# A change to a kernel

A Trainium2 kernel in Tile. Each change is traced through the code before it is run; then its result is given, and at the end why.

## The reference

~~~python
import numpy as np
import jax
import jax.numpy as jnp
def _softmax(x, axis=-1):
    return jax.nn.softmax(x, axis=axis)
def _gelu(x):
    return jax.nn.gelu(x, approximate=True)
def _silu(x):
    return jax.nn.silu(x)
def _sigmoid(x):
    return jax.nn.sigmoid(x)
def _layernorm(x, axis=-1, eps=1e-05):
    m = jnp.mean(x, axis=axis, keepdims=True)
    v = jnp.var(x, axis=axis, keepdims=True)
    return (x - m) / jnp.sqrt(v + eps)
def _scatter_add(tgt, idx, src, axis=0):
    return tgt.at[idx].add(src)
def _segment_sum(src, seg, n):
    return jax.ops.segment_sum(src, seg, n)
kernel_name = 'mk_flamingo_gated_d1_seqx_r4_6940cc'
def setup_inputs(seed: int=0):
    np.random.seed(seed)
    _w = jnp.asarray
    def _rec_inputs():
        import jax
        import jax.numpy as jnp
        _rk = jax.random.key(seed)
        x = -0.0002928 + 1 * jax.random.normal(jax.random.fold_in(_rk, 1), (64, 128, 256), jnp.float32)
        _lenS = 128 - jax.random.randint(jax.random.fold_in(_rk, 7), (64,), 0, max(1, 128 // 4) + 1, jnp.int32)
        _lenS2 = 128 - jax.random.randint(jax.random.fold_in(_rk, 8), (64,), 0, max(1, 128 // 4) + 1, jnp.int32)
        _ctx_1024P = jax.random.normal(jax.random.fold_in(_rk, 11), (64, 16, 256), jnp.float32)
        _ctx_1024c = jax.random.dirichlet(jax.random.fold_in(_rk, 511), 0.3 * jnp.ones((16,), jnp.float32), (64, 128))
        _ctx_1024t = jnp.einsum('bsk,bkd->bsd', _ctx_1024c, _ctx_1024P)
        _ctx_1024t = _ctx_1024t * jax.lax.rsqrt(jnp.mean(jnp.square(_ctx_1024t)) + 1e-12) * 0.953939
        ctx_1024 = -1.39393e-06 + 0.999914 * (_ctx_1024t + 0.3 * jax.random.normal(jax.random.fold_in(_rk, 611), (64, 128, 256), jnp.float32))
        _validS = jnp.arange(128)[None, :] < _lenS[:, None]
        _validS2 = jnp.arange(128)[None, :] < _lenS2[:, None]
        _causal = jnp.tril(jnp.ones((128, 128), dtype=bool))
        mask_BxS2_ik0 = jnp.where(jnp.broadcast_to(_validS2[:, :], (64, 128)), 0, 1).astype(jnp.int32)
        _g = jax.random.normal(jax.random.fold_in(_rk, 9001), (2, 1), jnp.float32)
        _g = jnp.sign(_g) * jnp.maximum(jnp.abs(_g), 1.0) + (_g == 0) * 1.0
        g_xattn = _g[0]
        g_ffn = _g[1]
        return (x, ctx_1024, mask_BxS2_ik0, g_xattn, g_ffn)
    x, ctx_1024, mask_BxS2_ik0, g_xattn, g_ffn = _rec_inputs()
    def _L0_xattn_setup():
        import jax, jax.numpy as jnp
        import numpy as np
        NUM_HEADS = 16
        key = jax.random.key(seed)
        ks = jax.random.split(key, 10)
        B, S, D = (2, 512, 256)
        q = jax.random.normal(ks[0], (B, S, D), dtype=jnp.float32)
        k = jax.random.normal(ks[1], (B, S, D), dtype=jnp.float32)
        v = jax.random.normal(ks[2], (B, S, D), dtype=jnp.float32)
        mask = jax.random.randint(ks[3], (B, S), 0, 2, dtype=jnp.int32)
        scale = 0.02
        Wq = jax.random.normal(ks[4], (D, D), dtype=jnp.float32) * scale
        bq = jax.random.normal(ks[5], (D,), dtype=jnp.float32) * scale
        Wk = jax.random.normal(ks[6], (D, D), dtype=jnp.float32) * scale
        bk = jax.random.normal(ks[7], (D,), dtype=jnp.float32) * scale
        Wv = jax.random.normal(ks[8], (D, D), dtype=jnp.float32) * scale
        bv = jax.random.normal(ks[9], (D,), dtype=jnp.float32) * scale
        return {'q': q, 'k': k, 'v': v, 'mask': mask, 'Wq': Wq, 'bq': bq, 'Wk': Wk, 'bk': bk, 'Wv': Wv, 'bv': bv}
    _L0_xattn_all = _L0_xattn_setup()
    _L0_xattn_in = {k: v for k, v in _L0_xattn_all.items() if k in ('Wq', 'bq', 'Wk', 'bk', 'Wv', 'bv')}
    del _L0_xattn_all
    def _L0_ffn_setup():
        import jax, jax.numpy as jnp
        import numpy as np
        B, T, C, H, E = (4, 512, 256, 512, 8)
        CAPACITY_FACTOR = 1.0
        key = jax.random.key(seed)
        ks = jax.random.split(key, 5)
        scale = 0.02
        return {'x': jax.random.normal(ks[0], (B, T, C), dtype=jnp.float32), 'Wg': jax.random.normal(ks[1], (E, C), dtype=jnp.float32) * scale, 'W1': jax.random.normal(ks[2], (E, H, C), dtype=jnp.float32) * scale, 'W2': jax.random.normal(ks[3], (E, C, H), dtype=jnp.float32) * scale, 'W3': jax.random.normal(ks[4], (E, H, C), dtype=jnp.float32) * scale}
    _L0_ffn_all = _L0_ffn_setup()
    _L0_ffn_in = {k: v for k, v in _L0_ffn_all.items() if k in ('Wg', 'W1', 'W2', 'W3')}
    del _L0_ffn_all
    return {'x': x, 'ctx_1024': ctx_1024, 'mask_BxS2_ik0': mask_BxS2_ik0, 'g_xattn': g_xattn, 'g_ffn': g_ffn, 'L0_xattn_Wq': _L0_xattn_in['Wq'], 'L0_xattn_bq': _L0_xattn_in['bq'], 'L0_xattn_Wk': _L0_xattn_in['Wk'], 'L0_xattn_bk': _L0_xattn_in['bk'], 'L0_xattn_Wv': _L0_xattn_in['Wv'], 'L0_xattn_bv': _L0_xattn_in['bv'], 'L0_ffn_Wg': _L0_ffn_in['Wg'], 'L0_ffn_W1': _L0_ffn_in['W1'], 'L0_ffn_W2': _L0_ffn_in['W2'], 'L0_ffn_W3': _L0_ffn_in['W3']}
def reference(x, ctx_1024, mask_BxS2_ik0, g_xattn, g_ffn, L0_xattn_Wq, L0_xattn_bq, L0_xattn_Wk, L0_xattn_bk, L0_xattn_Wv, L0_xattn_bv, L0_ffn_Wg, L0_ffn_W1, L0_ffn_W2, L0_ffn_W3):
    import jax
    import jax.numpy as jnp
    def _L0_xattn_ref(q, k, v, mask, Wq, bq, Wk, bk, Wv, bv):
        import jax, jax.numpy as jnp
        import numpy as np
        NUM_HEADS = 16
        B, S, D = q.shape
        H = NUM_HEADS
        dh = D // H
        Qh = (q @ Wq + bq).reshape(B, S, H, dh)
        Kh = (k @ Wk + bk).reshape(B, S, H, dh)
        Vh = (v @ Wv + bv).reshape(B, S, H, dh)
        scores = jnp.einsum('bqhd,bkhd->bhqk', Qh, Kh) / jnp.sqrt(jnp.float32(10.0))
        scores = jnp.where(mask[:, None, None, :] == 0, jnp.float32(-1000000000.0), scores)
        probs = jax.nn.softmax(scores, axis=-1)
        out = jnp.einsum('bhqk,bkhd->bqhd', probs, Vh).reshape(B, S, D)
        return out
    def _L0_ffn_ref(x, Wg, W1, W2, W3):
        import jax, jax.numpy as jnp
        import numpy as np
        B, T, C, H, E = (4, 512, 256, 512, 8)
        CAPACITY_FACTOR = 1.0
        b, t, c = x.shape
        e = Wg.shape[0]
        n = b * t
        capacity = max(1, int(CAPACITY_FACTOR * n / e))
        x_flat = x.reshape(n, c)
        scores = (x_flat @ Wg.T).T
        top_vals, token_idx = jax.lax.top_k(scores, capacity)
        token_w = jax.nn.softmax(top_vals, axis=-1)
        xg = x_flat[token_idx]
        h = jax.nn.silu(jnp.einsum('eic,ehc->eih', xg, W1)) * jnp.einsum('eic,ehc->eih', xg, W3)
        y = jnp.einsum('eih,ech->eic', h, W2) * token_w[..., None]
        out = jnp.zeros_like(x_flat).at[token_idx.reshape(-1)].add(y.reshape(-1, c))
        return out.reshape(b, t, c)
    x = x + jnp.tanh(g_xattn[0]) * _L0_xattn_ref(_layernorm(x, axis=-1), ctx_1024, ctx_1024, mask_BxS2_ik0, L0_xattn_Wq, L0_xattn_bq, L0_xattn_Wk, L0_xattn_bk, L0_xattn_Wv, L0_xattn_bv)
    x = x + jnp.tanh(g_ffn[0]) * _L0_ffn_ref(_layernorm(x, axis=-1), L0_ffn_Wg, L0_ffn_W1, L0_ffn_W2, L0_ffn_W3)
    return x
_drawn_inputs = setup_inputs
def setup_inputs(seed=0):
    import zlib
    import numpy as np
    out = dict(_drawn_inputs(seed))
    spreads = {}
    factors = {'L0_xattn_Wq': 6.76,
     'L0_xattn_bq': 8.0,
     'L0_xattn_Wk': 6.787,
     'L0_xattn_bk': 8.0,
     'L0_xattn_bv': 3.638,
     'L0_ffn_Wg': 8.0,
     'L0_ffn_W1': 8.0,
     'L0_ffn_W2': 8.0,
     'L0_ffn_W3': 8.0}
    for name, (base, spread) in spreads.items():
        noise = np.random.default_rng([zlib.crc32(name.encode()), seed]).standard_normal(out[name].shape)
        drawn = base * np.exp(spread * noise) if base else spread * noise
        out[name] = jnp.asarray(drawn.astype(out[name].dtype))
    for name, factor in factors.items():
        out[name] = (out[name] * factor).astype(out[name].dtype)
    return out
~~~

## The kernel

This version passes the check below. Parts that the changes do not touch are left out, as marked.

~~~python
import math
from contextlib import ExitStack
import concourse.bass as bass
import concourse.tile as tile
from concourse import bass_isa, mybir
from concourse._compat import with_exitstack
from concourse.masks import make_identity
# ... lines 8 to 13 stand in the diff
AX = mybir.AxisListType
PSUM = bass.MemoryType.PSUM
DRAM = bass.MemoryType.DRAM
P = 128
B, S, D = 64, 128, 256
N = B * S
H, DH = 16, 16
E, HID = 8, 512
CAP = N // E
GB = 4
NG = B // GB
GT = GB * S
ROW = D + E
EPS = 1e-5
SCALE = 1.0 / math.sqrt(10.0)
FAR = 16384.0
@with_exitstack
def gated_xattn_moe_kernel(
    ctx: ExitStack,
    tc: tile.TileContext,
    x: bass.AP,
    ctxT: bass.AP,
    mask: bass.AP,
    g_xattn: bass.AP,
    g_ffn: bass.AP,
    wq: bass.AP,
    bq: bass.AP,
    wk: bass.AP,
    bk: bass.AP,
    wv: bass.AP,
    bv: bass.AP,
    wg: bass.AP,
# ... lines 46 to 48 left out
    consts: bass.AP,
    out: bass.AP,
):
    nc = tc.nc
# ... lines 53 to 80 stand in the diff
    nc.vector.memset(ones_bf, 1.0)
    before = cp.tile([P, P], F32, name="before")
    nc.gpsimd.memset(before, 1.0)
    nc.gpsimd.affine_select(
        out=before, in_=before, compare_op=ALU.is_gt, fill=0.0, base=0,
        pattern=[[1, P]], channel_multiplier=-1,
    )
    before_bf = cp.tile([P, P], BF16, name="before_bf")
# ... lines 89 to 96 stand in the diff
        w1_sb = wp.tile([P, 2, HID], F32, name="w1_sb", tag="w1")
        w3_sb = wp.tile([P, 2, HID], F32, name="w3_sb", tag="w3")
        w2_sb = wp.tile([P, HID // P, D], F32, name="w2_sb", tag="w2")
        nc.sync.dma_start(out=w1_sb, in_=w1[e])
# ... lines 101 to 103 left out
    def split_expert(e):
        pairs = []
        for i, t in enumerate(wts.pop(e)):
            h = wp.tile(list(t.shape), F32R, name=f"wh{i}", tag=f"wh{i}")
            l = wp.tile(list(t.shape), F32R, name=f"wl{i}", tag=f"wl{i}")
            for c in range(2):
                cs = slice(c * t.shape[1] // 2, (c + 1) * t.shape[1] // 2)
                nc.scalar.copy(h[:, cs], t[:, cs])
# ... lines 112 to 306 stand in the diff
    lo = cp.tile([P, E, B], BF16, name="lo")
    hi = cp.tile([P, E, B], BF16, name="hi")
    it8 = cp.tile([P, E], BF16, name="it8")
    it128w = cp.tile([P, P, 16], BF16, name="it128w")
    tile0 = cp.tile([P, B], BF16, name="tile0")
    part = cp.tile([P, 1], F32, name="part")
    with tc.tile_pool(name="sel", bufs=1) as sl, tc.tile_pool(
        name="sel2", bufs=2
    ) as sl2, tc.tile_pool(name="ps_sel", bufs=1, space=PSUM) as ps_sel, tc.tile_pool(
        name="ps_cnt", bufs=2, space=PSUM
    ) as ps_cnt:
# ... lines 318 to 321 left out
        nc.gpsimd.iota(tile0, pattern=[[P, B]], base=0, channel_multiplier=0,
# ... lines 323 to 325 left out
        carry = sl.tile([P, E, B], F32, name="carry")
        nc.gpsimd.memset(carry, 1.0)
        nc.gpsimd.memset(carry[:, :, 0:1], 0.0)
        def wide(t):
            return t.unsqueeze(2).to_broadcast([P, E, B])
        top = sl.tile([P, E], F32, name="top")
        nc.vector.tensor_reduce(top, scores, AX.X, ALU.max)
        gtop = sl.tile([P, E], F32, name="gtop")
        nc.gpsimd.partition_all_reduce(gtop, top, P, bass_isa.ReduceOp.max)
        ex = sl.tile([P, E, B], F32, name="ex")
        nc.vector.tensor_tensor(ex, scores, wide(gtop), ALU.subtract)
        nc.scalar.activation(ex, ex, AF.Exp)
        exT = sl.tile([P, B, E], F32, name="exT")
        nc.scalar.copy(exT, ex.rearrange("p e t -> p t e"))
        nc.sync.dma_start(
            out=table[:, D:ROW].rearrange("(t p) e -> p t e", p=P), in_=exT
        )
        def reached(thr):
            cmp = sl2.tile([P, E, B], F32, name="cmp", tag="cmp")
            nc.vector.tensor_tensor(cmp, scores, wide(thr), ALU.is_ge)
            own = sl2.tile([P, E], F32, name="own", tag="own")
            nc.vector.tensor_reduce(own, cmp, AX.X, ALU.add)
# ... lines 348 to 353 left out
        thr = sl.tile([P, E], I32, name="thr")
        nc.vector.tensor_scalar(thr, cnt, CAP - 0.5, -1.0, ALU.is_lt, ALU.mult)
        for bit in range(30, -1, -1):
            cand = sl2.tile([P, E], I32, name="cand", tag="cand")
            nc.vector.tensor_scalar(cand, thr, 1 << bit, None, ALU.bitwise_xor)
            cnt = reached(cand.bitcast(F32))
            flip = sl2.tile([P, E], I32, name="flip", tag="flip")
            nc.vector.tensor_scalar(
                flip, cnt, CAP - 0.5, float(1 << bit), ALU.is_ge, ALU.mult
# ... lines 363 to 365 left out
        above = sl.tile([P, E, B], BF16, name="above")
        nc.vector.tensor_tensor(above, scores, wide(thr_f), ALU.is_gt)
        on = sl.tile([P, E, B], BF16, name="on")
        nc.vector.tensor_tensor(on, scores, wide(thr_f), ALU.is_equal)
        def ranks(sel, name):
            flat = sel.rearrange("p e t -> p (e t)")
            own = ps_sel.tile([P, E * B], F32, name=f"own_{name}")
            nc.tensor.matmul(own, before_bf, flat, start=True, stop=True)
            tot = ps_sel.tile([P, E * B], F32, name=f"tot_{name}")
            nc.tensor.matmul(tot, ones_bf, flat, start=True, stop=True)
# ... lines 376 to 420 left out
    NT = CAP // P
    HT = NT // 2
    NH = HID // P
    HW = HT * P
    with tc.tile_pool(name="idx", bufs=2) as ip, tc.tile_pool(
        name="hot", bufs=2
    ) as op, tc.tile_pool(name="rows", bufs=2 * NT) as rp, tc.tile_pool(
        name="ffn", bufs=2
    ) as fp, tc.tile_pool(name="ybuf", bufs=4) as yp, tc.tile_pool(
        name="ps_idx", bufs=1, space=PSUM
    ) as ps_idx, tc.tile_pool(name="ps_x", bufs=1, space=PSUM) as ps_x, tc.tile_pool(
        name="ps_h", bufs=2, space=PSUM
    ) as ps_h, tc.tile_pool(name="ps_y", bufs=2, space=PSUM) as ps_y:
        def gather(e):
# ... lines 435 to 447 left out
            ps = ps_idx.tile([P, 2 * NT], F32, name="ps_i", tag="idx")
# ... lines 449 to 467 left out
            rows = []
# ... lines 469 to 476 left out
        def turn(rows, half):
            mine = rows[half * HT : (half + 1) * HT]
            xh = fp.tile([P, 2, HW], F32R, name="xh", tag="xh")
            xl = fp.tile([P, 2, HW], F32R, name="xl", tag="xl")
            for c in range(2):
                ps = ps_x.tile([P, HW], F32, name="ps_xt", tag="xt")
                for t in range(HT):
                    nc.tensor.transpose(
                        ps[:, t * P : (t + 1) * P], mine[t][:, c * P : (c + 1) * P], ident
                    )
                nc.scalar.copy(xh[:, c, :], ps)
                nc.vector.tensor_tensor(xl[:, c, :], ps, xh[:, c, :].bitcast(F32), ALU.subtract)
            return xh, xl
        def up(w, x2):
# ... lines 491 to 494 left out
            for k in range(NH):
                ks = slice(k * P, (k + 1) * P)
                p1 = ps_h.tile([P, HW], F32, name="p1", tag="p1")
                p3 = ps_h.tile([P, HW], F32, name="p3", tag="p3")
                for ps, wh, wl in ((p1, w1h, w1l), (p3, w3h, w3l)):
                    n = 0
                    for a, b in ((wh, xh), (wl, xh), (wh, xl)):
                        for c in range(2):
                            nc.tensor.matmul(
                                ps, a[:, c, ks], b[:, c, :], start=(n == 0), stop=(n == 5)
# ... lines 505 to 508 left out
                hf = fp.tile([P, HW], F32, name="hf", tag="hf")
                nc.vector.tensor_tensor(hf, act, p3, ALU.mult)
                nc.scalar.copy(hh[:, k, :], hf)
                nc.vector.tensor_tensor(hl[:, k, :], hf, hh[:, k, :].bitcast(F32), ALU.subtract)
            return hh, hl
        def down(e, half, idx, rows, w, h2):
            w2h, w2l = w[2]
            hh, hl = h2
            for t in range(HT):
                n = half * HT + t
                py = ps_y.tile([P, D], F32, name="py", tag="py")
# ... lines 520 to 527 left out
                y = yp.tile([P, D], F32, name="y", tag="y")
                nc.vector.tensor_scalar(
                    y, py, rows[n][:, D + e : D + e + 1], tg_over_z[:, e : e + 1],
                    ALU.mult, ALU.mult,
                )
                nc.gpsimd.indirect_dma_start(
                    out=out,
                    out_offset=bass.IndirectOffsetOnAxis(ap=idx[:, n : n + 1], axis=0),
                    in_=y, in_offset=None, compute_op=ALU.add,
# ... lines 537 to 540 left out
        for e in range(E):
            idx, rows = ready
            for half in range(2):
                x2 = turn(rows, half)
# ... lines 545 to 549 left out
                if pend is not None:
                    down(*pend)
                pend = (e, half, idx, rows, w, h2)
            if e + 1 < E:
# ... lines 554 to 568 stand in the diff
    import concourse.bacc as bacc
    from concourse.bass_utils import run_bass_kernel_spmd
    v = {k: np.asarray(a) for k, a in inputs.items()}
    def halves(a):
        return a.reshape(*a.shape[:-2], a.shape[-2] // P, P, a.shape[-1]).swapaxes(-3, -2)
    ctx = v["ctx_1024"].reshape(NG, GB, S, 2, P).transpose(0, 4, 3, 1, 2).reshape(NG, P, 2, GT)
    given = {
        "x": v["x"].reshape(N, D),
        "ctxT": ctx,
        "mask": v["mask_BxS2_ik0"].reshape(1, N),
# ... lines 579 to 587 stand in the diff
        "w1": halves(v["L0_ffn_W1"].swapaxes(1, 2)),
        "w2": halves(v["L0_ffn_W2"].swapaxes(1, 2)),
        "w3": halves(v["L0_ffn_W3"].swapaxes(1, 2)),
        "consts": _consts(np, ml_dtypes),
# ... lines 592 to 594 left out
    for name, a in given.items():
        a = np.ascontiguousarray(a)
        arrays[f"in_{name}"] = a
        args.append(
            nc.dram_tensor(
# ... lines 600 to 602 left out
    args.append(nc.dram_tensor("out_0", (N, D), F32, kind="ExternalOutput").ap())
# ... lines 604 to 606 left out
    return np.asarray(r.results[0]["out_0"]).reshape(B, S, D)
~~~

## The check

Each version is built for the chip and then run in the instruction-level simulator with its race detector on. The run must end, and the outputs must be finite and agree with the reference within bounds. A version can fail by a data race, a semaphore race, a deadlock, NaN or inf, wrong values, a read of memory that it has not written, or a refusal by the build. The simulator fills memory that was never written with NaN and refuses most reads of bytes that still belong to an earlier tile. Tile gives a tile its slot at its first write; tiles of one tag take their slots in the order in which the code first writes them, while other ready work may be reordered; a deadlock over slots is found when the kernel is built.

## Change 1, to the kernel above

~~~diff
--- before.py
+++ after.py
@@ -8,6 +8,7 @@
 F32 = mybir.dt.float32
 F32R = mybir.dt.float32r
 BF16 = mybir.dt.bfloat16
+F16 = mybir.dt.float16
 I32 = mybir.dt.int32
 AF = mybir.ActivationFunctionType
 ALU = mybir.AluOpType
@@ -53,28 +54,9 @@
     cp = ctx.enter_context(tc.tile_pool(name="const", bufs=1))
     dram = ctx.enter_context(tc.tile_pool(name="dram", bufs=1, space=DRAM))
     table = dram.tile([N, ROW], F32, name="table")
-    cst = cp.tile([P, 3], F32, name="cst")
-    nc.sync.dma_start(out=cst, in_=consts)
-    wq_sb = cp.tile([P, 2, D], F32, name="wq_sb")
-    wk_sb = cp.tile([P, 2, D], F32, name="wk_sb")
-    wv_sb = cp.tile([P, 2, D], F32, name="wv_sb")
-    for t, src in ((wq_sb, wq), (wk_sb, wk), (wv_sb, wv)):
-        nc.scalar.dma_start(out=t, in_=src.rearrange("(c p) d -> p c d", p=P))
-    wg_sb = cp.tile([P, 2, E], F32, name="wg_sb")
-    nc.scalar.dma_start(out=wg_sb, in_=wg)
-    bq_sb = cp.tile([P, 2], F32, name="bq_sb")
-    nc.scalar.dma_start(out=bq_sb, in_=bq)
-    bk_sb = cp.tile([P, 2], F32, name="bk_sb")
-    nc.scalar.dma_start(out=bk_sb, in_=bk)
-    bv_sb = cp.tile([P, D], F32, name="bv_sb")
-    nc.scalar.dma_start(out=bv_sb, in_=bv.to_broadcast([P, D]))
-    gates = cp.tile([P, 2], F32, name="gates")
-    nc.scalar.dma_start(out=gates[:, 0:1], in_=g_xattn.to_broadcast([P, 1]))
-    nc.scalar.dma_start(out=gates[:, 1:2], in_=g_ffn.to_broadcast([P, 1]))
-    tg = cp.tile([P, 2], F32, name="tg")
-    nc.scalar.activation(tg, gates, AF.Tanh)
     ident = cp.tile([P, P], F32, name="ident")
     make_identity(nc, ident)
+    tg = cp.tile([P, 2], F32, name="tg")
     ones = cp.tile([P, P], F32, name="ones")
     nc.vector.memset(ones, 1.0)
     ones_bf = cp.tile([P, P], BF16, name="ones_bf")
@@ -89,8 +71,6 @@
     nc.vector.tensor_copy(before_bf, before)
     neg_half = cp.tile([P, GB], F32, name="neg_half")
     nc.vector.memset(neg_half, -0.5)
-    bqs = cp.tile([P, 2], F32, name="bqs")
-    nc.vector.tensor_scalar(bqs, bq_sb, SCALE, None, ALU.mult)
     scores = cp.tile([P, E, B], F32, name="scores")
     wts = {}
     def load_expert(e):
@@ -112,195 +92,439 @@
                 nc.gpsimd.tensor_tensor(l[:, cs], t[:, cs], h[:, cs].bitcast(F32), ALU.subtract)
             pairs.append((h, l))
         return pairs
-    with tc.tile_pool(name="load", bufs=3) as lp, tc.tile_pool(
-        name="proj", bufs=2
-    ) as pp, tc.tile_pool(name="small", bufs=4) as sp, tc.tile_pool(
-        name="head", bufs=3
-    ) as hp, tc.tile_pool(name="ps_sc", bufs=2, space=PSUM) as ps_sc, tc.tile_pool(
-        name="ps_pt", bufs=2, space=PSUM
-    ) as ps_pt, tc.tile_pool(name="ps_mm", bufs=2, space=PSUM) as ps_mm:
-        def layernorm(dst, src):
+    with ExitStack() as ph1:
+        def pool(name, bufs, **kw):
+            return ph1.enter_context(tc.tile_pool(name=name, bufs=bufs, **kw))
+        c1 = pool("const1", 1)
+        xp = pool("xload", 3)
+        lp = pool("load", 2)
+        ps_mm = pool("ps_mm", 2, space=PSUM)
+        ph0 = ExitStack()
+        st0 = ph0.enter_context(tc.tile_pool(name="stage", bufs=1))
+        cst = c1.tile([P, 4], F32, name="cst")
+        nc.sync.dma_start(out=cst, in_=consts)
+        gates = c1.tile([P, 2], F32, name="gates")
+        nc.sync.dma_start(out=gates[:, 0:1], in_=g_xattn.to_broadcast([P, 1]))
+        nc.sync.dma_start(out=gates[:, 1:2], in_=g_ffn.to_broadcast([P, 1]))
+        x_ld, c_ld = {}, {}
+        def load_group(g):
+            x_g = xp.tile([P, GB, D], F32, name="x_g", tag="x_g")
+            nc.sync.dma_start(
+                out=x_g, in_=x[g * GT : (g + 1) * GT, :].rearrange("(t p) d -> p t d", p=P)
+            )
+            c_g = lp.tile([P, 2, GT], F32, name="c_g", tag="c_g")
+            nc.sync.dma_start(out=c_g, in_=ctxT[g])
+            x_ld[g], c_ld[g] = x_g, c_g
+        load_group(0)
+        raw = {}
+        for nm, src in (("k", wk), ("q", wq), ("v", wv)):
+            t = st0.tile([P, 2, D], F32, name=f"w{nm}_raw")
+            nc.sync.dma_start(out=t, in_=src.rearrange("(c p) d -> p c d", p=P))
+            raw[nm] = t
+        braw = st0.tile([3, 3, D], F32, name="braw")
+        for i, src in enumerate((bq, bk, bv)):
+            nc.sync.dma_start(out=braw[:, i, :], in_=src.to_broadcast([3, D]))
+        mi = st0.tile([B, S], I32, name="mi")
+        nc.sync.dma_start(out=mi, in_=mask.rearrange("o (b s) -> (o b) s", s=S))
+        mr = st0.tile([3 * NG, GT], I32, name="mr")
+        for i in range(3):
+            nc.sync.dma_start(
+                out=mr[i * NG : (i + 1) * NG], in_=mask.rearrange("o (g k) -> (o g) k", k=GT)
+            )
+        wg_sb = c1.tile([P, 2, E], F32, name="wg_sb")
+        nc.sync.dma_start(out=wg_sb, in_=wg)
+        nc.scalar.activation(tg, gates, AF.Tanh)
+        neg_id = c1.tile([P, P], BF16, name="neg_id")
+        nc.vector.tensor_scalar(neg_id, ident, -1.0, None, ALU.mult)
+        id_bf = c1.tile([P, P], BF16, name="id_bf")
+        nc.vector.tensor_copy(id_bf, ident)
+        ones_w = c1.tile([3, GT], BF16, name="ones_w")
+        nc.vector.memset(ones_w, 1.0)
+        wq_s = c1.tile([P, 2, D], F32, name="wq_s")
+        nc.vector.tensor_scalar(
+            wq_s.rearrange("p c (d h) -> p c d h", h=H),
+            raw["q"].rearrange("p c (h d) -> p c d h", h=H), SCALE, None, ALU.mult,
+        )
+        wk_f = st0.tile([P, 2, D], F32, name="wk_f")
+        nc.vector.tensor_copy(
+            wk_f.rearrange("p c (d h) -> p c d h", h=H),
+            raw["k"].rearrange("p c (h d) -> p c d h", h=H),
+        )
+        wv_f = st0.tile([P, 2, D], F32, name="wv_f")
+        nc.vector.tensor_scalar(wv_f, raw["v"], tg[:, 0:1], None, ALU.mult)
+        def two(t, nm):
+            h = c1.tile([P, 2, D], F32R, name=f"{nm}_h")
+            l = c1.tile([P, 2, D], F32R, name=f"{nm}_l")
+            nc.vector.tensor_copy(h, t)
+            nc.vector.tensor_tensor(l, t, h.bitcast(F32), ALU.subtract)
+            return h, l
+        wk_2 = two(wk_f, "wk")
+        wv_2 = two(wv_f, "wv")
+        bf = st0.tile([3, 3, D], F32, name="bf")
+        for i in range(2):
+            src = braw[:, i, :].rearrange("p (h d) -> p d h", h=H)
+            dst = bf[:, i, :].rearrange("p (d h) -> p d h", h=H)
+            nc.vector.tensor_scalar(dst, src, SCALE if i == 0 else 1.0, None, ALU.mult)
+        nc.vector.tensor_scalar(bf[:, 2, :], braw[:, 2, :], tg[0:3, 0:1], None, ALU.mult)
+        b_parts = c1.tile([3, 3, D], BF16, name="b_parts")
+        bp = [st0.tile([3, 3, D], BF16, name=f"bp{i}") for i in range(3)]
+        rest = st0.tile([3, 3, D], F32, name="rest")
+        nc.vector.tensor_copy(bp[0], bf)
+        nc.vector.tensor_tensor(rest, bf, bp[0], ALU.subtract)
+        nc.vector.tensor_copy(bp[1], rest)
+        nc.vector.tensor_tensor(bp[2], rest, bp[1], ALU.subtract)
+        nc.vector.tensor_scalar(b_parts, bp[0], cst[0:3, 1:2], None, ALU.mult)
+        for i in (1, 2):
+            pick = st0.tile([3, 3, D], BF16, name=f"pick{i}")
+            nc.vector.tensor_scalar(pick, bp[i], cst[0:3, 1 + i : 2 + i], None, ALU.mult)
+            nc.vector.tensor_tensor(b_parts, b_parts, pick, ALU.add)
+        mf = st0.tile([B, S], F32, name="mf")
+        nc.vector.tensor_scalar(mf, mi, 0.0, None, ALU.not_equal)
+        some = st0.tile([B, 1], F32, name="some")
+        nc.vector.tensor_reduce(some, mf, AX.X, ALU.max)
+        some_w = st0.tile([B, P], F32, name="some_w")
+        nc.vector.tensor_copy(some_w, some.to_broadcast([B, P]))
+        live_ps = ps_mm.tile([P, GT], F32, name="live_ps", tag="mm")
+        nc.tensor.matmul(live_ps[:, :B], some_w, ident[:B, :B], start=True, stop=True)
+        live = c1.tile([P, B], F32, name="live")
+        nc.vector.tensor_copy(live, live_ps[:, :B])
+        live_bf = c1.tile([3, B], BF16, name="live_bf")
+        nc.vector.tensor_copy(live_bf, live[0:3, :])
+        mb = st0.tile([3 * NG, GT], BF16, name="mb")
+        nc.vector.tensor_scalar(mb, mr, 0.0, cst[: 3 * NG, 0:1], ALU.is_equal, ALU.mult)
+        mb_d = dram.tile([3, N], BF16, name="mb_d")
+        nc.sync.dma_start(out=mb_d.rearrange("t (g k) -> (t g) k", k=GT), in_=mb)
+        ph0.close()
+        kp = pool("stack", 1)
+        qp1 = pool("parts", 1)
+        ap1 = pool("projA", 1)
+        vp = pool("vals", 3)
+        pp = pool("post", 2)
+        sp = pool("small", 4)
+        hp = pool("head", 3)
+        ps_s = pool("ps_s", 2, space=PSUM)
+        ps_t = pool("ps_t", 2, space=PSUM)
+        ps_o = pool("ps_o", 2, space=PSUM)
+        HT2 = 2 * P
+        NR, MR, XR = 96, 99, 102
+        NST = 4
+        qst = [kp.tile([P, H, HT2], BF16, name=f"qst{i}") for i in range(NST)]
+        kst = [kp.tile([P, H, HT2], BF16, name=f"kst{i}") for i in range(NST)]
+        for t in (x for pair in zip(qst, kst) for x in pair):
+            nc.gpsimd.memset(t[NR:], 1.0)
+        def layernorm(dst, src, keep=None):
             st = sp.tile([P, GB, 6], F32, name="st", tag="st")
             mv = sp.tile([P, GB, 2], F32, name="mv", tag="mv")
             for j in range(GB):
                 nc.vector.bn_stats(st[:, j, :], src[:, j, :])
                 nc.vector.bn_aggr(mv[:, j, :], st[:, j, :])
+            nm = sp.tile([P, GB], F32, name="nm", tag="nm")
+            nc.gpsimd.tensor_scalar(nm, mv[:, :, 0], -1.0, None, ALU.mult)
             ve = sp.tile([P, GB], F32, name="ve", tag="ve")
-            nc.vector.tensor_scalar(ve, mv[:, :, 1], EPS, None, ALU.add)
+            nc.gpsimd.tensor_scalar(ve, mv[:, :, 1], EPS, None, ALU.add)
             rstd = sp.tile([P, GB], F32, name="rstd", tag="rstd")
             nc.gpsimd.tensor_tensor(rstd, ve, neg_half, ALU.pow)
+            if keep is not None:
+                nc.gpsimd.tensor_tensor(rstd, rstd, keep, ALU.mult)
             for j in range(GB):
-                nc.vector.tensor_scalar(
-                    dst[:, j, :], src[:, j, :], mv[:, j, 0:1], rstd[:, j : j + 1],
-                    ALU.subtract, ALU.mult,
-                )
-        def transpose_rows(dst, src):
-            for c in range(2):
-                ps = ps_mm.tile([P, GT], F32, name="ps_t", tag="mm")
-                for j in range(GB):
-                    nc.tensor.transpose(
-                        ps[:, j * P : (j + 1) * P], src[:, j, c * P : (c + 1) * P], ident
-                    )
-                if c == 0:
-                    nc.scalar.copy(dst[:, c, :], ps)
-                else:
-                    nc.vector.tensor_copy(dst[:, c, :], ps)
-        def load_group(g):
-            x_g = lp.tile([P, GB, D], F32, name="x_g", tag="x_g")
-            nc.sync.dma_start(
-                out=x_g, in_=x[g * GT : (g + 1) * GT, :].rearrange("(t p) d -> p t d", p=P)
-            )
-            c_g = lp.tile([P, 2, GT], F32, name="c_g", tag="c_g")
-            nc.sync.dma_start(out=c_g, in_=ctxT[g])
-            m_g = lp.tile([P, GT], I32, name="m_g", tag="m_g")
-            nc.sync.dma_start(
-                out=m_g, in_=mask[:, g * GT : (g + 1) * GT].to_broadcast([P, GT])
-            )
-            return x_g, c_g, m_g
-        def project(x_g, c_g, m_g):
-            keep = pp.tile([P, 2, GT], F32, name="keep", tag="keep")
-            for par in range(2):
-                nc.vector.tensor_scalar(
-                    keep[:, par, :], m_g, 0.0, cst[:, par : par + 1], ALU.not_equal, ALU.mult
-                )
-            mb = pp.tile([P, GT], BF16, name="mb", tag="mb")
-            nc.vector.tensor_scalar(mb, m_g, 0.0, cst[:, 2:3], ALU.is_equal, ALU.mult)
-            xn = pp.tile([P, GB, D], F32, name="xn", tag="xn")
-            layernorm(xn, x_g)
-            xnT = pp.tile([P, 2, GT], F32, name="xnT", tag="xnT")
-            transpose_rows(xnT, xn)
-            qT = pp.tile([P, 2, GT], F32, name="qT", tag="qT")
-            kT = pp.tile([P, 2, 2, GT], F32, name="kT", tag="kT")
-            for c in range(2):
-                pk = ps_mm.tile([P, GT], F32, name="pk", tag="mm")
+                nc.gpsimd.tensor_scalar(
+                    dst[:, j, :], src[:, j, :], nm[:, j : j + 1], rstd[:, j : j + 1],
+                    ALU.add, ALU.mult,
+                )
+        def transpose_rows(dst, src, c):
+            ps = ps_mm.tile([P, GT], F32, name="ps_tr", tag="mm")
+            for j in range(GB):
+                nc.tensor.transpose(
+                    ps[:, j * P : (j + 1) * P], src[:, j, c * P : (c + 1) * P], ident
+                )
+            nc.scalar.copy(dst[:, c, :], ps)
+        def three(ps, outs):
+            for t in range(3):
+                nc.scalar.copy(outs[t], ps)
+                if t < 2:
+                    nc.tensor.matmul(
+                        ps, neg_id, outs[t], start=False, stop=True, skip_group_check=True
+                    )
+        vals, halves_q, halves_k, x1s = {}, {}, {}, {}
+        def stage_a(g):
+            box = {}
+            def norm():
+                if g + 1 < NG:
+                    load_group(g + 1)
+                xn = ap1.tile([P, GB, D], F32, name="xn", tag="xn")
+                layernorm(xn, x_ld[g], live[:, g * GB : (g + 1) * GB])
+                box["xn"] = xn
+                ch = ap1.tile([P, 2, GT], F32R, name="ch", tag="ch")
+                cl = ap1.tile([P, 2, GT], F32R, name="cl", tag="cl")
+                c_g = c_ld.pop(g)
+                for c in range(2):
+                    nc.vector.tensor_copy(ch[:, c], c_g[:, c])
+                    nc.gpsimd.tensor_tensor(
+                        cl[:, c], c_g[:, c], ch[:, c].bitcast(F32), ALU.subtract
+                    )
+                box["c"] = ch, cl
+                box["xnT"] = ap1.tile([P, 2, GT], F32, name="xnT", tag="xnT")
+                box["q"] = qp1.tile([P, 3, 2, GT], BF16, name="q_parts", tag="q_parts")
+                box["k"] = qp1.tile([P, 3, 2, GT], BF16, name="k_parts", tag="k_parts")
+                box["qd"] = dram.tile([3, DH, H, GT], BF16, name=f"qd{g}")
+                box["kd"] = dram.tile([3, DH, H, GT], BF16, name=f"kd{g}")
+                va = vp.tile([P, GB, H, 50], BF16, name="va", tag="va")
+                nc.gpsimd.memset(va[:, :, :, 48:49], 1.0)
+                vals[g] = va
+            def turn(c):
+                transpose_rows(box["xnT"], box["xn"], c)
+            def query(c):
+                ps = ps_mm.tile([P, GT], F32, name="pq", tag="mm")
+                cs = slice(c * P, (c + 1) * P)
+                nc.tensor.matmul(
+                    ps, b_parts[:, 0, cs],
+                    live_bf[:, g * GB : (g + 1) * GB].unsqueeze(2).to_broadcast([3, GB, P]),
+                    start=True, stop=False,
+                )
                 for cc in range(2):
                     nc.tensor.matmul(
-                        pk, wk_sb[:, cc, c * P : (c + 1) * P], c_g[:, cc, :],
-                        start=(cc == 0), stop=(cc == 1),
-                    )
-                for par in range(2):
-                    nc.vector.scalar_tensor_tensor(
-                        kT[:, c, par, :], pk, bk_sb[:, c : c + 1], keep[:, par, :],
-                        ALU.add, ALU.mult,
-                    )
-            for c in range(2):
-                pq = ps_mm.tile([P, GT], F32, name="pq", tag="mm")
-                for cc in range(2):
+                        ps, wq_s[:, cc, cs], box["xnT"][:, cc, :], start=False, stop=(cc == 1)
+                    )
+                three(ps, [box["q"][:, t, c, :] for t in range(3)])
+            def key(c):
+                ps = ps_mm.tile([P, GT], F32, name="pk", tag="mm")
+                cs = slice(c * P, (c + 1) * P)
+                ch, cl = box["c"]
+                nc.tensor.matmul(ps, b_parts[:, 1, cs], ones_w, start=True, stop=False)
+                n = 0
+                for w, a in ((wk_2[0], ch), (wk_2[1], ch), (wk_2[0], cl)):
+                    for cc in range(2):
+                        nc.tensor.matmul(
+                            ps, w[:, cc, cs], a[:, cc, :], start=False, stop=(n == 5)
+                        )
+                        n += 1
+                three(ps, [box["k"][:, t, c, :] for t in range(3)])
+            def value(jj):
+                ps = ps_mm.tile([P, 2, D], F32, name="pv", tag="mm")
+                ch, cl = box["c"]
+                nc.tensor.matmul(
+                    ps, ones_w[:, :P], b_parts[:, 2, :].unsqueeze(1).to_broadcast([3, 2, D]),
+                    start=True, stop=False,
+                )
+                for i in range(2):
+                    tok = slice((2 * jj + i) * P, (2 * jj + i + 1) * P)
+                    n = 0
+                    for a, w in ((ch, wv_2[0]), (cl, wv_2[0]), (ch, wv_2[1])):
+                        for cc in range(2):
+                            nc.tensor.matmul(
+                                ps[:, i], a[:, cc, tok], w[:, cc, :],
+                                start=False, stop=(i == 1 and n == 5),
+                            )
+                            n += 1
+                va = vals[g]
+                v4 = ps.rearrange("p j (h d) -> p j h d", d=DH)
+                for t in range(3):
+                    out_t = va[:, 2 * jj : 2 * jj + 2, :, t * DH : (t + 1) * DH]
+                    nc.scalar.copy(out_t, v4)
+                    if t < 2:
+                        for i in range(2):
+                            nc.tensor.matmul(
+                                v4[:, i], neg_id, out_t[:, i], start=False, stop=True,
+                                skip_group_check=True,
+                            )
+            def put(nm):
+                for t in range(3):
+                    nc.sync.dma_start(
+                        out=box[nm + "d"][t].rearrange("(c d) h k -> (d h) c k", c=2),
+                        in_=box[nm][:, t],
+                    )
+            return [
+                norm, lambda: key(0), lambda: key(1), lambda: put("k"),
+                lambda: turn(0), lambda: turn(1), lambda: query(0), lambda: query(1),
+                lambda: put("q"), lambda: value(0), lambda: value(1),
+            ], box
+        def stacks(hf, box):
+            g = hf // 2
+            tok = slice((hf % 2) * HT2, (hf % 2 + 1) * HT2)
+            q, k = qst[hf % NST], kst[hf % NST]
+            r = 0
+            for n in (3, 2, 1):
+                nc.sync.dma_start(
+                    out=k[r : r + DH * n], in_=box["kd"][0:n, :, :, tok],
+                )
+                nc.sync.dma_start(
+                    out=q[r : r + DH * n],
+                    in_=box["qd"][3 - n, :, :, tok].unsqueeze(0).to_broadcast([n, DH, H, HT2]),
+                )
+                r += DH * n
+            nc.sync.dma_start(
+                out=k[NR:MR],
+                in_=mb_d[:, hf * HT2 : (hf + 1) * HT2].unsqueeze(1).to_broadcast([3, H, HT2]),
+            )
+            halves_q[hf], halves_k[hf] = q, k
+        mx_of = {}
+        def stage_s(b):
+            hf, i2 = b // 2, b % 2
+            tok = slice(i2 * P, (i2 + 1) * P)
+            def bank(i):
+                if i2 == 0 and i == 0:
+                    mx_of[hf] = sp.tile([P, 2, H], F32, name="mx", tag="mx")
+                q, k = halves_q[hf], halves_k[hf]
+                sc = ps_s.tile([P, 4, P], F32, name="sc", tag="sc")
+                for m in range(4):
+                    h = 4 * i + m
                     nc.tensor.matmul(
-                        pq, wq_sb[:, cc, c * P : (c + 1) * P], xnT[:, cc, :],
-                        start=(cc == 0), stop=(cc == 1),
-                    )
-                nc.scalar.activation(
-                    qT[:, c, :], pq, AF.Identity, bias=bqs[:, c : c + 1], scale=SCALE
-                )
-            return qT, kT, mb
-        def attend(j, x_g, c_g, qT, kT, mb, x1_g):
-            tok = slice(j * P, (j + 1) * P)
-            pv_ps = ps_mm.tile([P, GT], F32, name="pv", tag="mm")
-            for cc in range(2):
-                nc.tensor.matmul(
-                    pv_ps[:, :D], c_g[:, cc, tok], wv_sb[:, cc, :],
-                    start=(cc == 0), stop=(cc == 1),
-                )
-            va = hp.tile([P, H, DH + 1], F32, name="va", tag="va")
-            nc.gpsimd.memset(va[:, :, DH : DH + 1], 1.0)
-            nc.vector.tensor_tensor(
-                va[:, :, :DH],
-                pv_ps[:, :D].rearrange("p (h d) -> p h d", d=DH),
-                bv_sb.rearrange("p (h d) -> p h d", d=DH),
-                ALU.add,
-            )
-            po = None
-            for pair in range(2):
-                sc = ps_sc.tile([P, 2, 4, P], F32, name="sc", tag="sc")
-                for ii in range(2):
-                    i = 2 * pair + ii
-                    r = slice(32 * i, 32 * i + 32)
+                        sc[:, m, :], q[:MR, h, tok], k[:MR, h, tok], start=True, stop=True
+                    )
+                nc.vector.tensor_reduce(
+                    mx_of[hf][:, i2, 4 * i : 4 * i + 4], sc, AX.X, ALU.max
+                )
+            def finish():
+                mx = mx_of.pop(hf)
+                nm = sp.tile([P, 2, 3, H], BF16, name="nmx", tag="nmx")
+                neg = sp.tile([P, 2, H], F32, name="neg", tag="neg")
+                nc.gpsimd.tensor_scalar(neg, mx, -1.0, None, ALU.mult)
+                nc.gpsimd.tensor_scalar(nm[:, :, 0, :], mx, -1.0, None, ALU.mult)
+                nc.gpsimd.tensor_tensor(neg, neg, nm[:, :, 0, :], ALU.subtract)
+                nc.gpsimd.tensor_scalar(nm[:, :, 1, :], neg, 1.0, None, ALU.mult)
+                nc.gpsimd.tensor_tensor(nm[:, :, 2, :], neg, nm[:, :, 1, :], ALU.subtract)
+                mt = ps_mm.tile([3 * H, 2, P], BF16, name="mt", tag="mm")
+                for i in range(2):
+                    nc.tensor.transpose(
+                        mt[:, i, :], nm[:, i].rearrange("p t h -> p (t h)"), id_bf
+                    )
+                ms = sp.tile([3 * H, 2, P], BF16, name="ms", tag="ms")
+                nc.scalar.copy(ms, mt)
+                nc.sync.dma_start(out=halves_q[hf][MR:XR], in_=ms)
+            ps = [lambda i=i: bank(i) for i in range(4)]
+            if i2 == 1:
+                ps.append(finish)
+            return ps
+        def stage_p(b):
+            g, j = b // GB, b % GB
+            hf, i2 = b // 2, b % 2
+            tok = slice(i2 * P, (i2 + 1) * P)
+            box = {}
+            def score(i):
+                if i == 0 and j == 0:
+                    x1s[g] = pp.tile([P, GB, D], F32, name="x1_g", tag="x1_g")
+                q, k = halves_q[hf], halves_k[hf]
+                st = ps_t.tile([P, 4, P], F32, name="sct", tag="sct")
+                for m in range(4):
+                    h = 4 * i + m
                     nc.tensor.matmul(
-                        sc[:, ii],
-                        ones_bf[r, :],
-                        mb[r, tok].unsqueeze(1).to_broadcast([32, 4, P]),
-                        start=True, stop=False,
-                    )
-                for c in range(2):
-                    for ii in range(2):
-                        i = 2 * pair + ii
-                        r = slice(32 * i, 32 * i + 32)
+                        st[:, m, :], k[:XR, h, tok], q[:XR, h, tok], start=True, stop=True
+                    )
+                pf = hp.tile([P, 4, P], F32, name="pf", tag="pf")
+                nc.scalar.activation(pf, st, AF.Exp)
+                phi = hp.tile([P, 4, P], F16, name="phi", tag="phi")
+                nc.scalar.activation(phi, st, AF.Exp)
+                plo = hp.tile([P, 4, P], F16, name="plo", tag="plo")
+                eng = nc.gpsimd if i % 2 else nc.vector
+                eng.tensor_tensor(plo, pf, phi, ALU.subtract)
+                box[i] = phi, plo
+            def weigh(i):
+                if i % 2 == 0:
+                    box["po"] = ps_o.tile([P, 8, 50], F32, name="po", tag="po")
+                if i == 0:
+                    box["at"] = hp.tile([P, H, DH], F32, name="at", tag="at")
+                po = box["po"]
+                phi, plo = box.pop(i)
+                for m in range(4):
+                    h = 4 * i + m
+                    o = po[:, h % 8, 0:49]
+                    v = vals[g][:, j, h, 0:49]
+                    nc.tensor.matmul(o, phi[:, m, :], v, start=True, stop=False)
+                    nc.tensor.matmul(o, plo[:, m, :], v, start=False, stop=True)
+                if i % 2 == 1:
+                    hs = slice(4 * i - 4, 4 * i + 4)
+                    rden = sp.tile([P, 8], F32, name="rden", tag="rden")
+                    nc.vector.reciprocal(rden, po[:, :, 48])
+                    rs = sp.tile([P, 8, DH], F32, name="rs", tag="rs")
+                    nc.vector.tensor_reduce(
+                        rs, po[:, :, 0:48].rearrange("p h (t d) -> p h d t", t=3), AX.X, ALU.add
+                    )
+                    nc.vector.tensor_tensor(
+                        box["at"][:, hs, :], rs,
+                        rden.unsqueeze(2).to_broadcast([P, 8, DH]), ALU.mult,
+                    )
+                if i == 3:
+                    nc.gpsimd.tensor_tensor(
+                        x1s[g][:, j, :], box["at"].rearrange("p h d -> p (h d)"),
+                        x_ld[g][:, j, :], ALU.add,
+                    )
+            return score, weigh
+        def stage_r(g):
+            box = {}
+            def norm():
+                x_ld.pop(g)
+                x1_g = x1s.pop(g)
+                rows = slice(g * GT, (g + 1) * GT)
+                nc.sync.dma_start(
+                    out=out[rows, :].rearrange("(t p) d -> p t d", p=P), in_=x1_g
+                )
+                xn2 = pp.tile([P, GB, D], F32, name="xn2", tag="xn2")
+                layernorm(xn2, x1_g)
+                nc.sync.dma_start(
+                    out=table[rows, 0:D].rearrange("(t p) d -> p t d", p=P), in_=xn2
+                )
+                box["xn2"] = xn2
+                box["xn2T"] = pp.tile([P, 2, GT], F32, name="xn2T", tag="xn2T")
+            def route():
+                xn2T = box["xn2T"]
+                ps = ps_mm.tile([P, GT], F32, name="ps_rt", tag="mm")
+                for j in range(GB):
+                    for cc in range(2):
                         nc.tensor.matmul(
-                            sc[:, ii, 2 * c : 2 * c + 2, :], qT[r, c, tok], kT[r, c, :, tok],
-                            start=False, stop=(c == 1),
+                            ps[:, j * E : (j + 1) * E],
+                            xn2T[:, cc, j * P : (j + 1) * P], wg_sb[:, cc, :],
+                            start=(cc == 0), stop=(cc == 1),
                         )
-                scf = sc.rearrange("p i m k -> p (i m) k")
-                top = sp.tile([P, 8], F32, name="top", tag="top")
-                nc.vector.tensor_reduce(top, scf, AX.X, ALU.max)
-                pr = hp.tile([P, 8, P], F32, name="pr", tag="pr")
-                nc.vector.tensor_tensor(
-                    pr, scf, top.unsqueeze(2).to_broadcast([P, 8, P]), ALU.subtract
-                )
-                nc.scalar.activation(pr, pr, AF.Exp)
-                if po is None:
-                    po = ps_mm.tile([P, GT], F32, name="po", tag="mm")
-                for ii in range(2):
-                    i = 2 * pair + ii
-                    pt = ps_pt.tile([P, 4, P], F32, name="pt", tag="pt")
-                    for m in range(4):
-                        nc.tensor.transpose(pt[:, m, :], pr[:, 4 * ii + m, :], ident)
-                    ptS = hp.tile([P, 4, P], F32, name="ptS", tag="ptS")
-                    nc.scalar.copy(ptS, pt)
-                    for m in range(4):
-                        h = 8 * (m // 2) + 2 * i + m % 2
-                        nc.tensor.matmul(
-                            po[:, h * (DH + 1) : (h + 1) * (DH + 1)],
-                            ptS[:, m, :], va[:, h, :],
-                            start=True, stop=True,
-                        )
-            pov = po[:, : H * (DH + 1)].rearrange("p (h d) -> p h d", d=DH + 1)
-            rden = sp.tile([P, H], F32, name="rden", tag="rden")
-            nc.vector.reciprocal(rden, pov[:, :, DH])
-            nc.vector.tensor_scalar(rden, rden, tg[:, 0:1], None, ALU.mult)
-            x1v = x1_g[:, j, :].rearrange("p (h d) -> p h d", d=DH)
-            nc.vector.tensor_tensor(
-                x1v, pov[:, :, :DH], rden.unsqueeze(2).to_broadcast([P, H, DH]), ALU.mult
-            )
-            nc.vector.tensor_tensor(x1_g[:, j, :], x1_g[:, j, :], x_g[:, j, :], ALU.add)
-        def route(g, x1_g):
-            rows = slice(g * GT, (g + 1) * GT)
-            nc.sync.dma_start(
-                out=out[rows, :].rearrange("(t p) d -> p t d", p=P), in_=x1_g
-            )
-            xn2 = pp.tile([P, GB, D], F32, name="xn2", tag="xn2")
-            layernorm(xn2, x1_g)
-            nc.sync.dma_start(
-                out=table[rows, 0:D].rearrange("(t p) d -> p t d", p=P), in_=xn2
-            )
-            xn2T = pp.tile([P, 2, GT], F32, name="xn2T", tag="xn2T")
-            transpose_rows(xn2T, xn2)
-            ps = ps_mm.tile([P, GT], F32, name="ps_s", tag="mm")
-            for j in range(GB):
-                for cc in range(2):
-                    nc.tensor.matmul(
-                        ps[:, j * E : (j + 1) * E],
-                        xn2T[:, cc, j * P : (j + 1) * P], wg_sb[:, cc, :],
-                        start=(cc == 0), stop=(cc == 1),
-                    )
-            nc.vector.tensor_copy(
-                scores[:, :, g * GB : (g + 1) * GB],
-                ps[:, : GB * E].rearrange("p (t e) -> p e t", e=E),
-            )
-        loaded = {0: load_group(0)}
-        pending = None
-        for g in range(NG):
-            if g + 1 < NG:
-                loaded[g + 1] = load_group(g + 1)
-            x_g, c_g, m_g = loaded.pop(g)
-            qT, kT, mb = project(x_g, c_g, m_g)
-            x1_g = lp.tile([P, GB, D], F32, name="x1_g", tag="x1_g")
-            for j in range(GB):
-                attend(j, x_g, c_g, qT, kT, mb, x1_g)
-                if j == 0 and pending is not None:
-                    route(*pending)
-            pending = (g, x1_g)
-        route(*pending)
+                nc.vector.tensor_copy(
+                    scores[:, :, g * GB : (g + 1) * GB],
+                    ps[:, : GB * E].rearrange("p (t e) -> p e t", e=E),
+                )
+            return [
+                norm, lambda: transpose_rows(box["xn2T"], box["xn2"], 0),
+                lambda: transpose_rows(box["xn2T"], box["xn2"], 1), route,
+            ]
+        AHEAD_A, AHEAD_S = 9, 3
+        a_queue, box_of = [], {}
+        late = None
+        r_queue = []
+        for b in range(-AHEAD_A, B + 6):
+            ab = b + AHEAD_A
+            if ab % GB == 0 and ab // GB < NG:
+                pieces, bx = stage_a(ab // GB)
+                box_of[ab // GB] = bx
+                a_queue += pieces
+            todo = []
+            sb = b + AHEAD_S
+            need = b + AHEAD_S + 2
+            pre = []
+            if need % 2 == 0 and 0 <= need < B:
+                pre.append(lambda hf=need // 2: stacks(hf, box_of[hf // 2]))
+            s_pieces = stage_s(sb) if 0 <= sb < B else []
+            p_now = stage_p(b) if 0 <= b < B else None
+            if b >= GB and b % GB == 0 and b // GB - 1 < NG:
+                r_queue += stage_r(b // GB - 1)
+            na = -(-len(a_queue) // (GB - ab % GB))
+            a_now, a_queue = a_queue[:na], a_queue[na:]
+            r_now, r_queue = r_queue[:1], r_queue[1:]
+            fill = a_now + r_now
+            for f in pre:
+                f()
+            for i in range(4):
+                if p_now:
+                    p_now[0](i)
+                if s_pieces:
+                    s_pieces.pop(0)()
+                if late is not None:
+                    late()
+                    late = None
+                n = -(-len(fill) // (4 - i))
+                for f in fill[:n]:
+                    f()
+                fill = fill[n:]
+                if p_now:
+                    late = lambda w=p_now[1], i=i: w(i)
+            for f in s_pieces:
+                f()
     wp = ctx.enter_context(tc.tile_pool(name="ffn_w", bufs=2))
     load_expert(0)
     tg_over_z = cp.tile([P, E], F32, name="tg_over_z")
@@ -554,15 +778,14 @@
                 w = wn
         down(*pend)
 def _consts(np, ml_dtypes):
-    p = np.arange(P)
-    even = (p // DH) % 2 == 0
     a = np.float32(-1e9).astype(ml_dtypes.bfloat16).astype(np.float32)
     b = np.float32(-1e9 - float(a)).astype(ml_dtypes.bfloat16).astype(np.float32)
     c = np.float32(-1e9 - float(a) - float(b))
     assert float(c) == float(c.astype(ml_dtypes.bfloat16))
-    parts = np.zeros(32, np.float32)
-    parts[:3] = a, b, c
-    return np.stack([even, ~even, np.tile(parts, 4)], axis=1).astype(np.float32)
+    out = np.zeros((P, 4), np.float32)
+    out[: 3 * NG, 0] = np.repeat([a, b, c], NG)
+    out[:3, 1:4] = np.eye(3)
+    return out
 def kernel(**inputs):
     import ml_dtypes
     import numpy as np
@@ -579,9 +802,9 @@
         "g_xattn": v["g_xattn"].reshape(1, 1),
         "g_ffn": v["g_ffn"].reshape(1, 1),
         "wq": v["L0_xattn_Wq"],
-        "bq": v["L0_xattn_bq"].reshape(2, P).T,
+        "bq": v["L0_xattn_bq"].reshape(1, D),
         "wk": v["L0_xattn_Wk"],
-        "bk": v["L0_xattn_bk"].reshape(2, P).T,
+        "bk": v["L0_xattn_bk"].reshape(1, D),
         "wv": v["L0_xattn_Wv"],
         "bv": v["L0_xattn_bv"].reshape(1, D),
         "wg": halves(v["L0_ffn_Wg"].T),
~~~

### Trace

1. Hunks, in order.
   - `F16` is added.
   - The const loads leave `cp`; `tg` is declared later and `bqs` goes.
   - Phase 1 is rewritten. It has pools `const1`, `xload`(3), `load`(2), `stage` (closed early), `stack`, `parts`, `projA`, `vals`(3), `post`(2), `small`(4) and `head`(3). Its PSUM pools are `ps_mm`, `ps_s`, `ps_t` and `ps_o`, two buffers each.
   - New DRAM tiles are `mb_d`, `qd{g}` and `kd{g}`. A software-pipelined loop runs b = -9..69.
   - `_consts` becomes [P,4]. `bq` and `bk` become (1,D).

2. PSUM space. `mm`, `sc` and `sct` are 512 fp32, which is 2048 B. `po` is 8*50*4 = 1600 B and pads to a bank. Four pools times two gives 8 banks of 8. `live_ps` and `mt` share tag `mm`. This closes.

3. SBUF bytes per partition.
   - `stack` 8*8192 = 65536; `const1` about 13824; visible `cp` about 10496, even counting the later tiles.
   - `xload` 12288; `load` 8192; `parts` 12288; `projA` 16384; `vals` 19200; `post` 24576; `head` 15360; `small` 4*1728 = 6912.
   - The sum is 205056. The Trainium skill's SBUF page gives about 208 KiB usable, so about 7,700 B remain. `stage` is closed by `ph0.close()` before `stack` opens. Omitted `cp` tiles, if any, are not visible.

4. Constants. `out[: 3 * NG, 0]` fills 48 rows with a, b, c, 16 each. `mr` has rows i*16..i*16+15 per copy, so `mb` row t*16+g is part t of group g. `mb_d.rearrange("t (g k) -> (t g) k")` has the same order. The identity sits in columns 1:4, and `cst[0:3, 1+i:2+i]` for i=1,2 picks columns 2 and 3. `b_parts` partition t thus holds bias part t.

5. Column order. Are heads scrambled? `wq_s` and `wk_f` put column d*16+h; `bf` permutes biases 0 and 1 the same way, and V stays h-major. Chunk c, partition p is d = 8c+p//16, h = p%16. `"(c d) h k -> (d h) c k"` with c=2 writes exactly that. This closes.

6. Stack rows. For n = 3, 2, 1, r is 0, 48, 80 and ends at 96 = `NR`. Q part 0 meets K parts 0,1,2; part 1 meets 0,1; part 2 meets 0. Dropped products are near 2^-24. K rows 96:99 are mask parts against Q ones; Q rows 99:102 are negated max parts against K ones. The ones come from `nc.gpsimd.memset(t[NR:], 1.0)`, and only K 96:99 and Q 99:102 are later overwritten. No unwritten row is read: `[:MR]` is 99 rows, `[:XR]` is 102.

7. The DMA into `q[MR:XR]` has shape [3,16,256] from `ms` [48,2,128]. Flat order t,h,i,k agrees on both sides. Similarly [48,16,256] receives [3,16,16,256]. Is this the partition-step trap? The destination keeps partitions in dim 0 and only the DRAM side has extra dims. In the `ms` case the SBUF source also has partitions in dim 0. The addressing is legal; whether the builder wants equal shapes is not shown, so some risk remains. No dtype changes, so HWDGE is allowed.

8. Fully masked batches. `some`=0 gives `live`=0, `rstd` times 0, and the bias times `live_bf` is 0, so q=0. Every score is then a+b+c = -1e9, a multiple of 512 that fits fp32 exactly. Its three-part negation cancels it to 0, exp gives 1, and the row is uniform as in the reference. Partly masked rows underflow to 0 at masked keys.

9. Split through PSUM. `three` copies `ps`, then adds `neg_id` times the bf16 part with `start=False`. The bias matmul with `start=True` covered all 512 columns, in `value` too (2*256). The Trainium skill's PSUM page says such a matmul adds where the bit is set, and engine reads do not alter bits. Copy and matmul on one tile are ordered by tracked dependencies. In `weigh` each 49-column pair finishes before the next `start=True`, so bank-wide bit clearing harms nothing.

10. `mt` is a bf16 transpose of bf16 `nm` with `id_bf`: runs of 128 elements, even and aligned, so every pair fills a word. Later users of the bank begin with `start=True` or overwrite. `finish` works on SBUF only for GpSimd. GpSimd in `layernorm`, the `plo` subtraction and the x1 add also touch only SBUF.

11. Operands of `weigh`: `phi`/`plo` are fp16 and `va` is bf16. Both are 2-byte; the Trainium skill does not say that they must be equal. Elements 0:48 come from three `out_t` copies, element 48 from the memset; element 49 is never read. `rs` sums the three parts, `rden` inverts column 48. The tanh gate is already in `wv_f` and the V bias, so x1 is right.

12. Pipeline by hand. Group g has 11 pieces split 3,3,3,2 over b=4g-9..4g-6. `put("k")` runs at 4g-8 and `put("q")` at 4g-7; `stacks(2g)` at b=4g-5; `stage_s(4g)` at 4g-3; `finish` of that half at 4g-2; `stage_p` at 4g. First trip: b=-5 gives need=0 after group 0 finished at -6. Middle: hf=8 goes to stack 0 at b=11; its former user hf=4 had its last score at b=9. Last: hf=31 goes at b=57, `finish` at 60, scores at 62 and 63.

13. Slot cycles. `x_g`(g+3) is loaded by norm(g+2) at b=4g-1, while `x_g`(g) is read until the late `weigh(3)` in b=4g+4, so four tiles are wanted with three slots. Does that last reader depend on the load? It needs `sct`, `po`, `va`(g) and stack rows from `finish` at b=4g; each `mm` tile it needs precedes turn(g+3) in code. layernorm(g+3) waits, but nothing for group g follows from it except stage_r, which does not read `x_g`. It is a stall with no cycle. `va`(g+3), first written at b=4g+3, waits on the same reader and closes the same way. `ch`, `xn` and the parts tiles (one buffer) have their last reads before the next group's first writes.

14. Tail. At b=64, i=0, `late()` runs `weigh(3)` of 63 before `fill` calls stage_r(15)'s norm, so `x1_g[:,3,:]` exists and `x_ld.pop` comes after its use. Pieces run at 64..67. `scores` is complete.

15. Weighing. No certain fault appears. The riskiest new accesses are the row-stacked q/k reads under the four-stack ring, closed by `qst[hf % NST]` being reused two trips after its last score, and the three-slot `x_g` ring, closed by step 13. Residual risk is a builder refusal of the fp16/bf16 pair or unequal DMA shapes, or unseen `cp` space. The forecast is a pass.

Verdict before the run: it passes the check (chance of passing: 70 in 100).

### Result

The version passed the check.

## Why change 1 passed

A near version gave wrong values:

~~~text
output 0 (64, 128, 256): relative error 1.652e-01 (under 2e-2 is asked for); farthest at (0, 2, 43): -19.94912338256836 for -8.388254165649414
~~~

From that version to this one:

~~~diff
--- before.py
+++ after.py
@@ -303,14 +303,16 @@
                 ps = ps_mm.tile([P, 2, D], F32, name="pv", tag="mm")
                 ch, cl = box["c"]
+                nc.tensor.matmul(
+                    ps, ones_w[:, :P], b_parts[:, 2, :].unsqueeze(1).to_broadcast([3, 2, D]),
+                    start=True, stop=False,
+                )
                 for i in range(2):
                     tok = slice((2 * jj + i) * P, (2 * jj + i + 1) * P)
-                    nc.tensor.matmul(
-                        ps[:, i], ones_w[:, :P], b_parts[:, 2, :], start=True, stop=False
-                    )
                     n = 0
                     for a, w in ((ch, wv_2[0]), (cl, wv_2[0]), (ch, wv_2[1])):
                         for cc in range(2):
                             nc.tensor.matmul(
-                                ps[:, i], a[:, cc, tok], w[:, cc, :], start=False, stop=(n == 5)
+                                ps[:, i], a[:, cc, tok], w[:, cc, :],
+                                start=False, stop=(i == 1 and n == 5),
                             )
                             n += 1
~~~

The easiest place to break was the bank shared by two tokens' rows in `value`. The tile `ps` is [P, 2, 256] fp32, 2048 B, exactly one PSUM bank. The bias matmul that opens it takes `b_parts[:, 2, :].unsqueeze(1).to_broadcast([3, 2, D])` and covers both halves with a single `start=True`. Every later matmul, the `neg_id` ones included, has `start=False`.

The rule comes from the Trainium skill's PSUM page: a first matmul clears the written bits of the whole 2 KiB bank on its quadrants, and a later matmul overwrites where the bit is clear.

The near version issued `start=True` inside `for i in range(2)`. The second one cleared the bits of `ps[:, 0]`, whose sum was already complete. The data stayed, so `nc.scalar.copy(out_t, v4)` still took the right high part h. The first `neg_id` matmul then wrote -h there instead of adding. The second part became -h, the next matmul added h and left 0, and the three parts sum to about 0.

Values for the first token block of each pair were thus lost. That matches a finite error of 1.652e-01, farthest in batch 0, which is such a block. The message names no instruction, but these lines are the whole difference.

On a chip. No chip run of this version is shown, and a pass in the simulator leaves that open.

The trace in hindsight. The forecast was right. Step 9 decided it: it found one `start=True` over "all 512 columns, in `value` too (2*256)" and applied the add-where-set rule. It did not spell out what a second `start=True` would do in that bank, and step 15 ranked other accesses as riskiest.

The sums of step 3 recount to 205056 and about 7,700.

Step 13 is incomplete. It does not mention that the `x_g` load for g+3 stands in code at b=4g-1 on `nc.sync`, ahead of the `q[MR:XR]` DMA at b=4g that the last reader of `x_g`(g) needs. Other ready work may be reordered, so the waiting load need not hold that DMA back, and the pass shows no deadlock.

Steps 7 and 11 left doubts about unequal DMA shapes and the fp16/bf16 pair. The build and run accepted both. Step 3 left a doubt about unseen `cp` space; space sufficed.

To carry over. When a PSUM tile that fills one bank is built in several column ranges and added to after a read, check that no `start=True` for one range is issued between another range's first matmul and its last `start=False` add.
